# A change to a kernel

A Trainium2 kernel in raw Bass. Each change is traced through the code before it is run; then its result is given, and at the end why.

## The inputs

The reference program's inputs, by name, type and shape:

~~~text
x: float32 [4, 256, 128]
ctx_1024: float32 [4, 256, 128]
mask_Bx1xSxS2_fk1: float32 [4, 1, 256, 256]
mask_Bx1xSxS2_bf1: bool [4, 1, 256, 256]
L0_attn_w_q: float32 [128, 16, 64]
L0_attn_w_k: float32 [128, 16, 64]
L0_attn_w_v: float32 [128, 16, 64]
L0_attn_w_o: float32 [128, 16, 64]
L0_xattn_Wq: float32 [128, 128]
L0_xattn_Wk: float32 [128, 128]
L0_xattn_Wv: float32 [128, 128]
L0_ffn_rhs: float32 [128, 128]
L1_attn_in_proj_w: float32 [512, 128]
L1_attn_conv_w: float32 [256, 1, 4]
L1_attn_conv_b: float32 [256]
L1_attn_x_proj_w: float32 [40, 256]
L1_attn_dt_proj_w: float32 [256, 8]
L1_attn_dt_proj_b: float32 [256]
L1_attn_A_log: float32 [256, 16]
L1_attn_D: float32 [256]
L1_attn_out_proj_w: float32 [128, 256]
L1_attn_conv_b_w: float32 [256, 1, 4]
L1_attn_conv_b_b: float32 [256]
L1_attn_x_proj_b_w: float32 [40, 256]
L1_attn_dt_proj_b_w: float32 [256, 8]
L1_attn_dt_proj_b_b: float32 [256]
L1_attn_A_b_log: float32 [256, 16]
L1_attn_D_b: float32 [256]
L1_xattn_wq: float32 [128, 128]
L1_xattn_bq: float32 [128]
L1_xattn_wk: float32 [128, 128]
L1_xattn_bk: float32 [128]
L1_xattn_wv: float32 [128, 128]
L1_xattn_bv: float32 [128]
L1_xattn_wo: float32 [128, 128]
L1_xattn_bo: float32 [128]
L1_ffn_ln_gamma: float32 [128]
L1_ffn_ln_beta: float32 [128]
L1_ffn_fc1_q: int32 [128, 512]
L1_ffn_fc1_scales: float32 [1, 512]
L1_ffn_fc1_bias: float32 [512]
L1_ffn_fc2_q: int32 [512, 128]
L1_ffn_fc2_scales: float32 [4, 128]
L1_ffn_fc2_bias: float32 [128]
L2_attn_Wq: float32 [128, 128]
L2_attn_Wk: float32 [128, 128]
L2_attn_Wv: float32 [128, 128]
L2_attn_Wg: float32 [128, 128]
L2_attn_Wgk1: float32 [128, 16]
L2_attn_Wgk2: float32 [16, 128]
L2_attn_bgk2: float32 [128]
L2_attn_gamma: float32 [128]
L2_attn_beta: float32 [128]
L2_attn_Wout: float32 [128, 128]
L2_xattn_Wsym: float32 [1, 64]
L2_xattn_Wq: float32 [192, 128]
L2_xattn_bq: float32 [128]
L2_xattn_Wk: float32 [192, 128]
L2_xattn_bk: float32 [128]
L2_xattn_Wv: float32 [192, 128]
L2_xattn_bv: float32 [128]
L2_xattn_Wo: float32 [128, 128]
L2_xattn_bo: float32 [128]
L2_xattn_distance_scale: float32 [1]
L2_xattn_parity_strength: float32 [1]
L2_xattn_localization_length: float32 [1]
L2_ffn_router_w: float32 [8, 128]
L2_ffn_w_gate: float32 [8, 176, 128]
L2_ffn_w_up: float32 [8, 176, 128]
L2_ffn_w_down: float32 [8, 128, 176]
L3_attn_wq: float32 [128, 128]
L3_attn_bq: float32 [128]
L3_attn_wk: float32 [128, 128]
L3_attn_bk: float32 [128]
L3_attn_wv: float32 [128, 128]
L3_attn_bv: float32 [128]
L3_attn_wo: float32 [128, 128]
L3_attn_bo: float32 [128]
L3_attn_rot_cos: float32 [512, 4]
L3_attn_rot_sin: float32 [512, 4]
L3_xattn_Wq: float32 [128, 128]
L3_xattn_Wkv: float32 [16, 128]
L3_xattn_Wc: float32 [128, 128]
L3_ffn_wqkv: float32 [2, 128, 1536]
L3_ffn_q_scale: float32 [2, 64]
L3_ffn_k_scale: float32 [2, 64]
L3_ffn_wo: float32 [2, 512, 128]
L3_ffn_ln_g: float32 [2, 128]
L3_ffn_ln_b: float32 [2, 128]
L3_ffn_w1: float32 [2, 128, 682]
L3_ffn_b1: float32 [2, 682]
L3_ffn_w2: float32 [2, 341, 128]
L3_ffn_b2: float32 [2, 128]
~~~

## The kernel

This version passes the check below. Parts that the changes do not touch are left out, as marked.

~~~python
import math
from contextlib import ExitStack
import numpy as np
import concourse.bass as bass
from concourse import mybir
F32 = mybir.dt.float32
U32 = mybir.dt.uint32
U8 = mybir.dt.uint8
I32 = mybir.dt.int32
ACT = mybir.ActivationFunctionType
ALU = mybir.AluOpType
AX = mybir.AxisListType
P = 128
B = 4
S = 256
# ... lines 16 to 28 left out
        self.bank = [stack.enter_context(nc.psum_tensor(f"bank{i}", [P, HALF], F32)) for i in range(8)]
# ... lines 30 to 90 left out
def stream(K, tag, jobs, banks=8, dve_first=None, act_first=None, act_last=None, on_pool=None, on_sync=None, needs=None, pe_last=None):
# ... lines 92 to 97 left out
    with ExitStack() as stack:
        sem = Sems(nc, stack, tag)
        product_done = sem("product_done")
# ... lines 101 to 103 left out
        def _(pe):
            for j, (_, rows, products, _) in enumerate(jobs):
# ... lines 106 to 114 left out
                last.then_inc(product_done, 1)
# ... lines 116 to 118 left out
        def _(act):
            if act_first:
                act_first(act)
            for j, (eng, _, _, evacuate) in enumerate(jobs):
                if eng == "act":
                    act.wait_ge(product_done, j + 1)
# ... lines 125 to 136 left out
        def _(dve):
# ... lines 138 to 140 left out
            for j, (eng, _, _, evacuate) in enumerate(jobs):
                if eng == "dve":
                    dve.wait_ge(product_done, j + 1)
# ... lines 144 to 166 left out
def norm_of_centred(K, tag, banks, products=None, bias=None, inputs=None):
    nc, x = K.nc, K.x
    with ExitStack() as stack:
# ... lines 170 to 173 left out
        centred, squared, var_done = sem("centred"), sem("squared"), sem("var_done")
# ... lines 175 to 180 left out
        def _(pe):
# ... lines 182 to 191 left out
            for h in range(2):
                pe.wait_ge(squared, h + 1)
                nc.tensor.matmul(var_bank[h][:], K.w("average"), square[:, h], start=True, stop=True).then_inc(var_done, 1)
        @block.scalar
        def _(act):
            nc.scalar.preload_act_table_set(LN_EXP)
            if bias is not None:
                act.wait_ge(bias_done, 1)
                nc.scalar.activation(shift[:], bias_bank[:, 0:1], ACT.Copy).then_inc(shift_ready, 1)
                act.wait_ge(shift_ready, 1)
            for h in range(2):
                if products:
                    act.wait_ge(centred, h + 1)
                nc.scalar.activation(square[:, h], banks[h][:], ACT.Square, bias=0.0 if bias is None else shift[:]
                                     ).then_inc(squared, 1)
# ... lines 207 to 225 left out
def add_and_norm(K, tag, products=None, bias=None, y=None, add=None, inputs=None, result=None):
    nc, x = K.nc, K.x
    with ExitStack() as stack:
# ... lines 229 to 232 left out
        squared, var_done = sem("squared"), sem("var_done")
# ... lines 234 to 239 left out
        def _(pe):
# ... lines 241 to 250 left out
            for h in range(2):
                pe.wait_ge(squared, h + 1)
                nc.tensor.matmul(K.bank[4 + h][:], average, square[:, h], start=True, stop=True).then_inc(var_done, 1)
        @block.scalar
        def _(act):
            nc.scalar.preload_act_table_set(LN_EXP)
            for h in range(2):
                act.wait_ge(centred, h + 1)
                nc.scalar.activation(square[:, h], K.bank[2 + h][:], ACT.Square).then_inc(squared, 1)
# ... lines 260 to 292 left out
def attention(K, tag, H, DH, q, k, v, outT, mask, masked_from, batches=B, centre_ahead=False):
# ... lines 294 to 302 left out
    with ExitStack() as stack:
# ... lines 304 to 375 left out
        def _(act):
# ... lines 377 to 386 left out
            def take(i):
# ... lines 388 to 390 left out
                nc.scalar.activation(probsT[:, i % NT, 1], turned_bank[1][:, 0:WIDTH], ACT.Copy).then_inc(taken[1], 1)
# ... lines 392 to 453 left out
    K.shiftsT, K.nothing = sb("shiftsT", [P, 2, 2, 2, 64], BF16), sb("nothing", [P, 8])
# ... lines 455 to 463 left out
def attention8(K, tag, q, k, v, out, mask=None, maskT=None, regrouped=False):
# ... lines 465 to 470 left out
    with ExitStack() as stack:
# ... lines 472 to 666 left out
        def _(act):
            for b in range(B):
                for i in (2 * b, 2 * b + 1):
                    nc.scalar.activation(piece(i, 0), piece(i), ACT.Copy).then_inc(rounded, 1)
# ... lines 671 to 673 left out
                for i in (2 * b, 2 * b + 1):
                    act.wait_ge(less, i + 1)
                    nc.scalar.activation(piece(i, 1), left(i), ACT.Copy).then_inc(rounded2, 1)
# ... lines 677 to 681 left out
            def preload(p):
                n, t = divmod(p, 2)
                nc.scalar.activation(shifted_bank[2 * t + 1][:], flat_mask(n // NG8), ACT.Copy).then_inc(preloaded, 1)
            if masked:
                for b in range(B):
                    nc.scalar.activation(mask_parts[:, 0, b], flat_mask(b), ACT.Copy).then_inc(mask_rounded, 1)
                for b in range(B):
                    act.wait_ge(mask_less, b + 1)
                    nc.scalar.activation(mask_parts[:, 1, b], mask_rest[:, b], ACT.Copy).then_inc(mask_rounded2, 1)
# ... lines 691 to 694 left out
            def take_shifts(n):
# ... lines 696 to 698 left out
                nc.scalar.activation(shifts[:, n % 2], shifts_bank[:, 0:S], ACT.Copy).then_inc(shifts_taken, 1)
# ... lines 700 to 709 left out
            def gather(b):
# ... lines 711 to 713 left out
                nc.scalar.activation(gathered[:], out_bank[:], ACT.Copy).then_inc(out_gathered, 1)
# ... lines 715 to 818 left out
def copy_job(K, eng, rows, n, pairs, dst):
    def evacuate(bank):
        src = bank[0:rows, 0:n]
        if eng == "act":
            return K.nc.scalar.activation(dst, src, ACT.Copy)
# ... lines 824 to 828 left out
def L0_attn(K):
    nc, x = K.nc, K.x
    H, DH = 16, 64
# ... lines 832 to 880 left out
def L0_xattn(K):
# ... lines 882 to 885 left out
    with ExitStack() as stack:
# ... lines 887 to 892 left out
        with ExitStack() as inner:
            sem = Sems(nc, inner, "L0_xattn_project")
            product_done, turned_done, v_taken = sem("product_done"), sem("turned_done"), sem("v_taken")
# ... lines 896 to 905 left out
            def _(pe):
                for i, (src, w, ws, _, _, _) in enumerate(sides):
                    for h in range(2):
# ... lines 909 to 911 left out
                        last.then_inc(product_done, 1)
                pe.wait_ge(wv_ready, 1)
                for c4 in range(2):
# ... lines 915 to 919 left out
                    last.then_inc(product_done, 1)
            @block.scalar
            def _(act):
                for c4 in range(2):
                    act.wait_ge(product_done, 4 + c4 + 1)
                    nc.scalar.activation(v[:, 4 * c4:4 * c4 + 4, :], K.bank[2 * c4][:].rearrange(
                        "p (c d) -> p c d", c=4), ACT.Copy).then_inc(v_taken, 1)
            @block.vector
            def _(dve):
                chain = Chain(dve, own)
                for i, (_, _, _, cos, sin, dst) in enumerate(sides):
                    for h in range(2):
                        dve.wait_ge(product_done, 2 * i + h + 1)
# ... lines 933 to 952 left out
def L0_ffn(K):
# ... lines 954 to 956 left out
    with ExitStack() as stack:
# ... lines 958 to 967 left out
        stream(K, "L0_ffn_rows", [
            ("act", P, [(c * P, P, [(x[:, (4 * c4 + c) * P:(4 * c4 + c + 1) * P], ident)]) for c in range(4)],
             lambda bank, c4=c4: nc.scalar.activation(rows[:, 4 * c4:4 * c4 + 4, :],
                                                      bank[:].rearrange("p (c d) -> p c d", c=4), ACT.Copy))
# ... lines 972 to 989 left out
        stream(K, "L0_ffn_turn", [copy_job(K, "dve", P, P, [(wints[:], ident)], rhs[:])] + [
            ("act", P, [(c * P, P, [(ints[:, 4 * c4 + c, :], ident)]) for c in range(4)],
             lambda bank, c4=c4: nc.scalar.activation(halves(lhs)[c4], bank[:], ACT.Copy)) for c4 in range(2)])
# ... lines 993 to 1005 left out
def L1_attn(K):
# ... lines 1007 to 1011 left out
    with ExitStack() as stack:
# ... lines 1013 to 1024 left out
        with ExitStack() as prep:
# ... lines 1026 to 1034 left out
            with ExitStack() as inner:
# ... lines 1036 to 1066 left out
                def _(act):
                    for j in range(D_CONV):
                        nc.scalar.activation(turned_taps[:, j], ident, ACT.Copy, scale=W("conv_w1")[:, j:j + 1]
                                             ).then_inc(taps_ready, 1)
                    nc.scalar.activation(half_guard[:], K.w("guard"), ACT.Copy, scale=0.5)
                    for side in range(2):
                        for c in range(DC):
                            nc.scalar.activation(skip[:, side, c], ident, ACT.Copy, scale=W(f"D{side}")[:, c:c + 1])
# ... lines 1075 to 1088 left out
                    nc.scalar.activation(select[:], W("every32").unsqueeze(2).to_broadcast([P, 2 * D_STATE, P]), ACT.Copy)
# ... lines 1090 to 1229 left out
def scan_states(K, A, dt, after_dt, udt, rows, mirrored, select, half_guard, r, w, state, z, copied):
# ... lines 1231 to 1238 left out
    with ExitStack() as stack:
# ... lines 1240 to 1280 left out
        def _(act):
            def decay(g, c):
# ... lines 1283 to 1286 left out
                if g % (2 * D_STATE) == 0:
                    edge = two(a_bank[c][:])[:, :, (S - 1) * d:(S - 1) * d + 1]
                    nc.scalar.activation(edge, two(ident[:, 0:2]), ACT.Copy, scale=0.0)
# ... lines 1290 to 1301 left out
            def ratio(g):
                act.wait_ge(tanh_done, g + 1)
                nc.scalar.activation(r[:, g % NS], r[:, g % NS], ACT.Copy, scale=0.5, bias=0.5).then_inc(r_done, 1)
            def copy_C(g):
# ... lines 1306 to 1308 left out
                nc.scalar.activation(copied[:, g // 2 % 2], C_bank[:], ACT.Copy).then_inc(C_copied, 1)
# ... lines 1310 to 1380 left out
def L1_xattn(K):
# ... lines 1382 to 1384 left out
    with ExitStack() as stack:
# ... lines 1386 to 1404 left out
        def scale_maskT(act):
            act.wait_ge(mask_in, 32)
            nc.scalar.activation(maskT[:], maskT[:], ACT.Copy, scale=-1e9)
# ... lines 1408 to 1415 left out
def norm_core(K, tag, src, dst, scale=None, shift=None, dve_first=None, on_sync=None, pe_last=None):
    nc = K.nc
    with ExitStack() as stack:
# ... lines 1419 to 1421 left out
        centred, squared = sem("centred"), sem("squared")
# ... lines 1423 to 1426 left out
        def _(pe):
# ... lines 1428 to 1430 left out
            for h in range(2):
                pe.wait_ge(squared, h + 1)
# ... lines 1433 to 1436 left out
        def _(act):
            nc.scalar.preload_act_table_set(LN_EXP)
            for h in range(2):
                if src is not None:
                    act.wait_ge(centred, h + 1)
                nc.scalar.activation(square[:, h], K.bank[2 + h][:], ACT.Square).then_inc(squared, 1)
# ... lines 1443 to 1492 left out
def L2_attn(K):
# ... lines 1494 to 1497 left out
    with ExitStack() as stack:
# ... lines 1499 to 1512 left out
        with ExitStack() as inner:
            sem = Sems(nc, inner, "L2_attn_scan")
            act_own, soft_done, logged, decayed, cut = (sem(n) for n in ("act_own", "soft_done", "logged", "decayed", "cut"))
            product_done, product_read, state_done, added = (sem(n) for n in (
                "product_done", "product_read", "state_done", "added"))
# ... lines 1518 to 1521 left out
            bank_of = lambda side, i, h: ring[number[side, i, h] % len(ring)]
            block = inner.enter_context(nc.Block())
            @block.tensor
            def _(pe):
# ... lines 1526 to 1531 left out
                for side, i in order:
# ... lines 1533 to 1535 left out
                    for h in range(2):
# ... lines 1537 to 1539 left out
                        nc.tensor.matmul(bank_of(side, i, h)[:], W(name)[:, i * P:(i + 1) * P], halves(x)[h],
                                         start=True, stop=True).then_inc(product_done, 1)
# ... lines 1542 to 1553 left out
            def _(dve):
                def enter(i):
                    for h in range(2):
                        dve.wait_ge(product_done, number["k", i, h] + 1)
                        nc.vector.tensor_tensor(halves(kv[:, i % 2])[h], bank_of("k", i, h)[:], halves(v)[h], ALU.mult
                                                ).then_inc(product_read, 1)
                def weigh(i):
                    for h in range(2):
                        sh = halves(state[:, i % 2])[h]
                        dve.wait_ge(product_done, number["q", i, h] + 1)
                        nc.vector.tensor_tensor(sh, sh, bank_of("q", i, h)[:], ALU.mult).then_inc(product_read, 1)
# ... lines 1565 to 1636 left out
def L2_ffn(K):
# ... lines 1638 to 1642 left out
    with ExitStack() as stack:
# ... lines 1644 to 1656 left out
        with ExitStack() as inner:
# ... lines 1658 to 1718 left out
            def _(act):
                act.wait_ge(shifted, 1)
                nc.scalar.activation(probs[:], probs[:], ACT.Exp).then_inc(exp_done, 1)
                for j in range(EARLY):
                    act.wait_ge(up_done, j + 1)
                    nc.scalar.activation(ahead[:, j, 0], K.bank[3 * (j % 2)][:], ACT.Silu).then_inc(taken_ahead, 1)
                    nc.scalar.activation(ahead[:, j, 1], K.bank[3 * (j % 2) + 1][:], ACT.Copy).then_inc(taken_ahead, 1)
# ... lines 1726 to 1790 left out
def regroup(K, q, k, v, on_pool):
# ... lines 1792 to 1796 left out
    with ExitStack() as stack:
# ... lines 1798 to 1809 left out
        product_done, packed_act, packed_dve = sem("product_done"), sem("packed_by_act"), sem("packed_by_dve")
# ... lines 1811 to 1830 left out
        def _(pe):
            for n in order:
                if n != "v":
                    pe.wait_ge(turned, 1 + "kq".index(n))
                for fq in range(4):
# ... lines 1836 to 1839 left out
                    last.then_inc(product_done, 1)
# ... lines 1841 to 1860 left out
        def _(act):
            def pack(n, fq):
                act.wait_ge(product_done, 4 * order.index(n) + (fq | 1) + 1)
# ... lines 1864 to 1870 left out
            for i, n in enumerate("kqv"):
                act.wait_ge(select_done, 2 * i + 1)
                nc.scalar.activation(head_target(n, 0), head_source(n, 0), ACT.Copy).then_inc(heads_act, 1)
            act.wait_ge(v_done, 1)
            nc.scalar.activation(v[:, 0:4, :], K.bank[4][:].rearrange("p (c d) -> p c d", c=4), ACT.Copy)
        @block.vector
        def _(dve):
# ... lines 1878 to 1897 left out
            for n in "kq":
                for fq in (2, 3):
                    dve.wait_ge(product_done, 4 * order.index(n) + (fq | 1) + 1)
# ... lines 1901 to 1920 left out
def L3_xattn(K):
# ... lines 1922 to 1926 left out
    with ExitStack() as stack:
# ... lines 1928 to 1932 left out
        with ExitStack() as prep:
# ... lines 1934 to 2015 left out
            def _(act):
                def take_kv(i):
                    cs = kv_chunks[i]
                    act.wait_ge(kv_done, i + 1)
                    nc.scalar.activation(kv[:, cs[0]:cs[-1] + 1, :], kv_bank[i][:, 0:len(cs) * KV].rearrange(
                        "p (c d) -> p c d", d=KV), ACT.Copy).then_inc(kv_taken, 1)
                def take_turn(b):
                    act.wait_ge(turned, b + 1)
                    nc.scalar.activation(pickT[:, 2 * b:2 * b + 2, :], scores_bank[b][:].rearrange("p (c s) -> p c s", c=2),
                                         ACT.Copy).then_inc(turn_taken, 1)
                def take_keys(h):
                    act.wait_ge(keys_done, h + 1)
                    nc.scalar.activation(k[:, 0, h * HALF:(h + 1) * HALF], keys_bank[h][:], ACT.Copy)
                for h in range(2):
                    act.wait_ge(probe_done, h + 1)
                    nc.scalar.activation(halves(probe)[h], probe_bank[h][:], ACT.Copy).then_inc(probe_taken, 1)
# ... lines 2032 to 2057 left out
                pick_keys(1)
                for h in range(2):
                    dve.wait_ge(q_done, h + 1)
                    nc.vector.tensor_scalar(q[:, 0, h * HALF:(h + 1) * HALF], q_bank[h][:], 0.0, 1 / math.sqrt(DH8),
                                            ALU.add, ALU.mult).then_inc(q_taken, 1)
                pick_keys(2)
                pick_keys(3)
                dve.wait_ge(values_done, 2)
                nc.vector.tensor_copy(v[:].rearrange("p c (h d) -> p c h d", d=DH8),
                                      values_bank[:, 0:2 * B * DH8].rearrange("p (c d) -> p c d", d=DH8).unsqueeze(2
                                                                                                    ).to_broadcast(
                                          [P, 2 * B, H8, DH8]))
        attention8(K, "L3_xattn_core", q[:, 0], k[:, 0], v, outT)
        norm_of_centred(K, "L3_xattn_norm", K.bank[0:2], lambda h: [(0, HALF, [(W("wc"), halves(outT)[h])])])
def shift_tokens(K, tag, dst, on_act=None, on_sync=None):
    nc = K.nc
    xb, db = (t[:].rearrange("p (b s) -> p b s", b=B) for t in (K.x, dst))
    hp = P // 2
    with nc.Block() as block:
        @block.vector
        def _(dve):
            nc.vector.tensor_copy(dst[0:hp], K.x[0:hp])
        @block.gpsimd
        def _(pool):
            nc.gpsimd.memset(db[hp:, :, 0:1], 0.0)
            nc.gpsimd.tensor_copy(db[hp:, :, 1:], xb[hp:, :, 0:S - 1])
        if on_act:
            @block.scalar
            def _(act):
                on_act(act)
        if on_sync:
            @block.sync
            def _(sp):
                on_sync(sp)
def add_to_x(K, tag, products, bias=None, on_sync=None):
    nc = K.nc
    stream(K, tag, [
        ("dve", P, [(0, HALF, products(h))],
         lambda bank, h=h: nc.vector.scalar_tensor_tensor(out=halves(K.x)[h], in0=bank[:],
                                                          scalar=0.0 if bias is None else bias, in1=halves(K.x)[h],
                                                          op0=ALU.add, op1=ALU.add)) for h in range(2)],
        on_sync=on_sync)
def L3_ffn(K, layer):
    nc, x = K.nc, K.x
    tag = f"L3_ffn{layer}"
    H, DH = 8, 64
    NG = H // 2
    HM = 3
    K.use_weights(tag)
    W = lambda n: K.w(f"{tag}.{n}")
    with ExitStack() as stack:
        def sb(name, shape, scope=stack):
            return scope.enter_context(nc.sbuf_tensor(f"{tag}_{name}", shape, F32))
        if layer == 0:
            K.x0 = K.stack.enter_context(nc.sbuf_tensor("x_before_local", [P, T], F32))
        shifted = sb("shifted", [P, T])
        outT = sb("outT", [P, NG, T])
        keep_x = (lambda act: nc.scalar.activation(K.x0[:], x[:], ACT.Copy)) if layer == 0 else None
        shift_tokens(K, tag + "_shift", shifted, on_act=keep_x, on_sync=K.fetch_next)
        with ExitStack() as attn:
            q, k = sb("q", [P, NG, T], attn), sb("k", [P, NG, T], attn)
            v = sb("v", [P, 2 * B, H * DH], attn)
            with ExitStack() as inner:
                sem = Sems(nc, inner, tag + "_qkv")
                own, table_ready, product_done, squared, rotated = (sem(n) for n in (
                    "dve_own", "table_ready", "product_done", "squared", "rotated"))
                added, bounded, act_own, rooted = (sem(n) for n in ("added", "bounded", "act_own", "rooted"))
                normed, turned, v_taken, turns_taken = (sem(n) for n in ("normed", "turned", "v_taken", "turns_taken"))
                TILES, HEADS, DEEP = 2 * B, 2 * H, DH // 2
                table = sb("table", [P, 2, 2, 2, DH], inner)
                square = sb("square", [P, 2, 2 * HALF], inner)
                part = sb("part", [P, 2, 2, 2 * HALF], inner)
                rows = sb("rows", [P, 2, 2 * HALF], inner)
                norm = sb("norm", [P, 2, HEADS], inner)
                heads = lambda ap: ap.rearrange("p (h d) -> p h d", d=DH)
                bank_of = lambda t, n: K.bank[3 * (t % 2) + n]
                turn_bank = K.bank[6:8]
                block = inner.enter_context(nc.Block())
                @block.tensor
                def _(pe):
# ... lines 2138 to 2143 stand in the diff
                            last = nc.tensor.matmul(bank_of(t, n)[:], shifted[:, t * P:(t + 1) * P], weights[n],
                                                    start=True, stop=True)
                            last.then_inc(product_done, 1)
                    products(0)
                    for t in range(TILES):
                        if t + 1 < TILES:
                            products(t + 1)
                        pe.wait_ge(normed, t + 1)
                        for side in range(2):
                            if t >= 1:
                                pe.wait_ge(turns_taken, 2 * (t - 1) + side + 1)
                            for g in range(NG):
                                at = side * HALF + g * P
                                last = nc.tensor.matmul(turn_bank[side][:, g * P:(g + 1) * P], rows[:, t % 2, at:at + P],
                                                        K.w("ident"), start=True, stop=True)
                            last.then_inc(turned, 1)
                @block.scalar
                def _(act):
                    nc.scalar.preload_act_table_set(LN_EXP)
                    def squares(t):
                        for side in range(2):
                            act.wait_ge(product_done, 3 * t + side + 1)
                            if t >= 2:
                                act.wait_ge(bounded, t - 1)
                            nc.scalar.activation(square[:, t % 2, side * HALF:(side + 1) * HALF], bank_of(t, side)[:],
                                                 ACT.Square).then_inc(squared, 1)
                    def roots(t):
                        act.wait_ge(bounded, t + 1)
# ... lines 2172 to 2189 stand in the diff
                    base = W("angles").rearrange("p (s n c d) -> p s n c d", s=2, n=2, c=2)
                    scales = W("scale_rows").rearrange("p (s d) -> p s d", s=2)
                    for side in range(2):
                        for n in range(2):
                            nc.vector.scalar_tensor_tensor(
                                out=table[:, side, n], in0=base[:, side, n], scalar=(8.0, 1.0)[side],
                                in1=scales[:, side].unsqueeze(1).to_broadcast([P, 2, DH]), op0=ALU.mult, op1=ALU.mult
                                ).then_inc(table_ready, 1)
                    dve.wait_ge(table_ready, 4)
                    def norms(t):
                        dve.wait_ge(rooted, t + 1)
                        dve.wait_ge(added, t + 1)
                        if t >= 2:
                            dve.wait_ge(turned, 2 * (t - 1))
                        nc.vector.tensor_tensor(heads(rows[:, t % 2]), heads(part[:, t % 2, 0]),
                                                norm[:, t % 2].unsqueeze(2).to_broadcast([P, HEADS, DH]), ALU.mult
# ... lines 2206 to 2212 stand in the diff
                                last = nc.vector.tensor_tensor(
# ... lines 2214 to 2219 stand in the diff
                            norms(t - 1)
                    norms(TILES - 1)
                @block.gpsimd
                def _(pool):
                    for t in range(TILES):
                        pool.wait_ge(rotated, t + 1)
                        straight, crossed = heads(part[:, t % 2, 0]), heads(part[:, t % 2, 1])
                        for lo, hi in ((0, DEEP), (DEEP, DH)):
                            other = slice(DEEP, DH) if lo == 0 else slice(0, DEEP)
                            last = nc.gpsimd.tensor_tensor(straight[:, :, lo:hi], straight[:, :, lo:hi],
                                                           crossed[:, :, other], ALU.add)
                        last.then_inc(added, 1)
            attention(K, tag + "_core", H, DH, q, k, v, outT,
                      mask=K.w("band").rearrange("p (c m) -> p c m", c=2), masked_from=(0, 0))
        add_to_x(K, tag + "_attn_add", lambda h: [(W("wo")[:, g * P:(g + 1) * P], outT[:, g, h * HALF:(h + 1) * HALF])
                                                  for g in range(NG)])
        shift_tokens(K, tag + "_shift2", shifted)
        norm_core(K, tag + "_pre", shifted, shifted, W("ln_g"), W("ln_b"))
        with ExitStack() as ff:
            hidden, gelu = sb("hidden", [P, HM, T], ff), sb("gelu", [P, HM, T], ff)
            at = lambda h: slice(h * HALF, (h + 1) * HALF)
            w1 = lambda m: W("w1")[:, m * P:(m + 1) * P]
            stream(K, tag + "_gates", [
                ("act", P, [(0, HALF, [(w1(HM + m), halves(shifted)[h])])],
                 lambda bank, m=m, h=h: nc.scalar.activation(gelu[:, m, at(h)], bank[:], ACT.Gelu,
                                                             bias=W("b1")[:, HM + m:HM + m + 1]))
                for m in range(HM) for h in range(2)])
            stream(K, tag + "_up", [
                ("dve", P, [(0, HALF, [(w1(m), halves(shifted)[h])])],
                 lambda bank, m=m, h=h: nc.vector.scalar_tensor_tensor(
                     out=hidden[:, m, at(h)], in0=bank[:], scalar=W("b1")[:, m:m + 1], in1=gelu[:, m, at(h)],
                     op0=ALU.add, op1=ALU.mult)) for m in range(HM) for h in range(2)])
            down = lambda h: [(W("w2")[:, m * P:(m + 1) * P], hidden[:, m, at(h)]) for m in range(HM)]
            add_to_x(K, tag + "_ff_add", down, W("b2"), on_sync=K.next_arrived if layer == 0 else None)
        if layer == 1:
            add_and_norm(K, tag + "_norm", y=halves(K.x0), result=K.dram["out"])
STAGES = {"L0_attn": L0_attn, "L0_xattn": L0_xattn, "L0_ffn": L0_ffn, "L1_attn": L1_attn,
          "L1_xattn": L1_xattn, "L1_ffn": L1_ffn, "L2_attn": L2_attn, "L2_xattn": L2_xattn,
          "L2_ffn": L2_ffn, "L3_attn": L3_attn, "L3_xattn": L3_xattn,
          "L3_ffn0": lambda K: L3_ffn(K, 0), "L3_ffn1": lambda K: L3_ffn(K, 1)}
def decoder(nc, dram, fields, stages):
    with ExitStack() as stack:
        K = Core(nc, stack, dram, fields, stages)
        K.result_out = stack.enter_context(nc.semaphore("result_out"))
        K.arrived = {n: stack.enter_context(nc.semaphore("arrived_" + n)) for n in (
            "first_tokens", "last_tokens", "first_wqk", "last_wqk", "wv", "const")}
        Sems.start(nc)
        for tag in stages:
            STAGES[tag](K)
def constants():
    f = np.float32
    row, col = np.arange(P)[:, None], np.arange(S)[None, :]
    c = {"ident": np.eye(P, dtype=f), "average": np.full((P, P), 1 / P, f),
         "centre": np.eye(P, dtype=f) - np.full((P, P), 1 / P, f),
         "eps": np.full((P, 1), EPS, f), "ones_row": np.ones((1, P), f),
         "minus_rows": np.concatenate([np.repeat(np.where(np.arange(P) % 64 // 3 == t, -1, 0).astype(f)[:, None], P, 1)
                                       for t in range(2)], 1),
         "first_rows": np.where(row % 32 < 16, 1, 0).astype(f), "last_rows": np.where(row % 32 < 16, 0, 1).astype(f),
         "sums_of_first": np.where((row == col[:, 0:P] + 16) & (col[:, 0:P] % 32 < 16), 1, 0).astype(f),
         "sums_of_last": np.where((row == col[:, 0:P] - 16) & (col[:, 0:P] % 32 >= 16), 1, 0).astype(f),
         "guard": np.full((P, 1), -math.log(GUARD), f)}
    c["band"] = np.concatenate([np.where((col <= row + sc * P) & (col >= row + sc * P - 64), 0, MASKED).astype(f)
                                for sc in range(2)], 1)
    return c
def local_angles():
    f = np.float32
    half_idx = np.arange(0, 64, 2, dtype=f)
    inv_freq = f(1.0) / f(10000.0) ** (half_idx / f(64))
    t = np.arange(S, dtype=f)
    freqs = (t[:, None] * inv_freq[None, :]).astype(np.float64)
    base = (half_idx + f(0.4 * 64)) / f(1.4 * 64)
    scale = base[None, :] ** ((t - S // 2) / f(32.0))[:, None]
    sign = np.repeat(np.array([-1, 1], f), 32)
    tables = []
    for side, sc in (("q", scale), ("k", f(1.0) / scale)):
        for n, fn, sg in (("cos", np.cos, 1), ("sin", np.sin, sign)):
            one = np.concatenate([fn(freqs).astype(f) * sc] * 2, 1) * sg
            one = one.astype(f)[:, np.arange(64) ^ (0 if n == "cos" else 32)]
            tables.append(chunks(one))
    return np.concatenate(tables, 1)
# ... lines 2300 to 2309 left out
    for side, sc in (("q", scale), ("k", f(1.0) / scale)):
# ... lines 2311 to 2402 left out
        ).astype(np.float32) for f4 in range(4)], 1)
# ... lines 2404 to 2464 left out
~~~

## The check

Each version is built for the chip and then run in the instruction-level simulator with its race detector on. The run must end, and the outputs must be finite and agree with the reference within bounds. A version can fail by a data race, a semaphore race, a deadlock, NaN or inf, wrong values, a read of memory that it has not written, or a refusal by the build. The simulator fills memory that was never written with NaN and refuses most reads of bytes that still belong to an earlier tile.

## Change 1, to the kernel above

~~~diff
--- before.py
+++ after.py
@@ -2138,6 +2138,7 @@
                     def products(t):
                         if t >= 2:
                             pe.wait_ge(rotated, t - 1)
+                            pe.wait_ge(squared, 2 * (t - 1))
                             pe.wait_ge(v_taken, t - 1)
                         weights = (W("wqk")[:, 0:HALF], W("wqk")[:, HALF:2 * HALF], W("wv"))
                         for n in range(3):
@@ -2172,18 +2173,22 @@
                         nc.scalar.activation(norm[:, t % 2], norm[:, t % 2], ACT.Ln).then_inc(act_own, 1)
                         act.wait_ge(act_own, t + 1)
                         nc.scalar.activation(norm[:, t % 2], norm[:, t % 2], ACT.Exp, scale=-0.5).then_inc(rooted, 1)
-                    squares(0)
-                    for t in range(TILES):
-                        act.wait_ge(product_done, 3 * t + 3)
-                        nc.scalar.activation(v[:, t], bank_of(t, 2)[:], ACT.Copy).then_inc(v_taken, 1)
-                        roots(t)
-                        if t + 1 < TILES:
-                            squares(t + 1)
+                    def take_turned(t):
                         for side in range(2):
                             act.wait_ge(turned, 2 * t + side + 1)
                             nc.scalar.activation((q, k)[side][:, :, t * P:(t + 1) * P],
                                                  turn_bank[side][:].rearrange("p (g s) -> p g s", g=NG), ACT.Copy
                                                  ).then_inc(turns_taken, 1)
+                    squares(0)
+                    for t in range(TILES):
+                        act.wait_ge(product_done, 3 * t + 3)
+                        nc.scalar.activation(v[:, t], bank_of(t, 2)[:], ACT.Copy).then_inc(v_taken, 1)
+                        if t + 1 < TILES:
+                            squares(t + 1)
+                        roots(t)
+                        if t >= 1:
+                            take_turned(t - 1)
+                    take_turned(TILES - 1)
                 @block.vector
                 def _(dve):
                     chain = Chain(dve, own)
@@ -2206,7 +2211,7 @@
                                                 ).then_inc(normed, 1)
                     for t in range(TILES):
                         for side in range(2):
-                            dve.wait_ge(squared, 2 * t + side + 1)
+                            dve.wait_ge(product_done, 3 * t + side + 1)
                             if t >= 2:
                                 dve.wait_ge(normed, t - 1)
                             for n in range(2):
@@ -2214,6 +2219,7 @@
                                     heads(part[:, t % 2, n, side * HALF:(side + 1) * HALF]), heads(bank_of(t, side)[:]),
                                     table[:, side, n, t % 2].unsqueeze(1).to_broadcast([P, H, DH]), ALU.mult)
                         last.then_inc(rotated, 1)
+                        dve.wait_ge(squared, 2 * t + 2)
                         chain.link(nc.vector.tensor_reduce(norm[:, t % 2], heads(square[:, t % 2]), AX.X, ALU.add))
                         nc.vector.tensor_scalar(norm[:, t % 2], norm[:, t % 2], 1e-24, None, ALU.max).then_inc(bounded, 1)
                         if t >= 1:
~~~

### Trace

1. The hunks in order.
 - PE `products(t)`: adds `pe.wait_ge(squared, 2 * (t - 1))` for t >= 2, ahead of reusing banks 3*(t%2)+0..2.
 - ACT: the turn copies become `take_turned(t)`, run one trip late. `squares(t + 1)` moves ahead of `roots(t)`. Touches `square`, `norm`, banks 0-5, banks 6 and 7, `q`, `k`, `turns_taken`.
 - DVE product reads: `squared` 2t+side+1 becomes `product_done` 3t+side+1, guarding reads of `bank_of(t, side)`.
 - DVE: adds `dve.wait_ge(squared, 2 * t + 2)` before the reduction of `square[:, t % 2]`.

2. PE bank reuse. For t=2, banks 0-2 hold tile 0. The waits are rotated >= 1, squared >= 2, v_taken >= 1. `squares(0)` gives exactly two increments and the v copy gives one. `rotated` sits on the last of tile 0's four DVE products. At t=7 the waits are 6, 12, 6, which cover tile 5 in banks 3-5. ACT and DVE completions are each covered, so overwriting an unread bank closes on these three waits together.

3. Can the reordered ACT queue deadlock? First trips: ACT runs squares(0) and the v copy at product_done 3, then squares(1) at 4 and 5. PE issues `products(1)` before its normed wait, so these are met. `roots(0)` needs bounded 1, which needs squared 2: met. DVE trip 1 needs product_done 4 and 5 and squared 4, sets bounded 2, then `norms(0)` needs rooted 1 and added 1. That gives normed 1, turned 2, and PE moves to `products(2)`.

4. ACT trip 1: v at product_done 6, squares(2) at 7 and 8 with bounded >= 1, roots(1) at bounded 2, then take_turned(0) at turned 1 and 2. PE's turns of tile 1 need normed 2. DVE trip 2 supplies it after product_done 7 and 8, squared 6 and rooted 2. They also need turns_taken 1 and 2, from take_turned(0). No link in that chain points back. Middle trip 4: squares(5) needs product_done 16 and 17, which PE issues after turning tile 3; that needs normed 4, from DVE trip 4 with rooted 4, set in ACT trip 3. It also needs turns_taken 5 and 6 for tile 2, taken at the end of ACT trip 3. Last trip 7: no squares, roots(7) at bounded 8, take_turned(6), then take_turned(7) at turned 15 and 16 after norms(7). The queues drain.

5. Buffers with two slots. `square[:, t % 2]`: squares(2) waits bounded >= 1, after the reduction of tile 0; squares(7) waits 6, after tile 5. The reduction of tile t follows squared 2t+2, so both halves are written. `norm` slot 0: DVE overwrites it for tile 2 after `norms(0)` was issued on its own strict FIFO, and that op waited rooted 1. Its completion is also required by `dve.wait_ge(normed, t - 1)` at t=2, value 1. `part` slot 0 closes on the same normed 1, whose op waited added 1 for Pool. `rows` slot 0 at norms(2) waits turned 2. Each reuse has its wait.

6. Turn banks 6 and 7: PE writes tile 1, side 0 after turns_taken 1 and side 1 after 2. ACT reads at turned 2t+side+1. The later copy changes timing only; at t=7 PE needs 13 and 14, delivered by take_turned(6) in ACT trip 7, before ACT waits for turned 15. Writer and reader still alternate per bank.

7. Are the first product reads ordered with the squares? ACT waits `product_done, 3 * t + side + 1`, then activates from `bank_of(t, side)[:]` with `ACT.Square`. DVE now waits the same `product_done` value and reads `heads(bank_of(t, side)[:])`. At t=0, side 0 both wait for 1 and read the whole of bank 0 on all 128 partitions. The earlier `squared` wait at this place made DVE start after ACT's read had completed.

8. Does another wait separate them? Before DVE's four tile 0 products there is only `table_ready`, 4, its own semaphore. ACT's squares(0) waits for nothing from DVE. For t=2, ACT waits bounded >= 1 and DVE waits normed >= 1; neither names the other's read of bank 0 for tile 2. The new squared 2t+2 wait stands after the products and the `rotated` increment, so it orders the reduction alone. The pair stays unordered for both sides of all eight tiles.

9. Both accesses are reads, so no byte is at risk of a write race. The Trainium skill's PSUM page nevertheless counts ScalarE-read with VectorE-read on one bank and quadrant as a collision, with wrong data for the colliding readers. Here bank and all four quadrants match, and both engines can be released by one matmul increment. The suspicion stands as a PSUM bank conflict. Whether the detector reports read against read is not printed.

10. The waits and slot reuse hold and no cycle exists. The one fault is the removed ACT-to-DVE order on `bank_of(t, side)`, first met at tile 0 or 1. The forecast is a bank conflict; the remaining doubt is the detector's treatment of two reads.

Verdict before the run: it fails with a data race (chance of passing: 27 in 100).

### Result

The version failed with a data race.

~~~text
PsumBankConflict: PSUM bank conflict (core 0): Activation READ(bank0) and the earlier DVE READ(bank0) both use PSUM bank 0, partitions 0-31, and nothing orders them: the earlier instruction is DVE instruction #1557 and engine Activation is only synchronized with DVE instructions through #1551.
Prior Instruction I-14143 : DVE TensorTensor out=[dt.float32@L3_ffn0_part_set+1024:[[4096, 128], [1, 512]]] in=[dt.float32@bank0_set:[[512, 128], [1, 512]], dt.float32@L3_ffn0_table_set+128:[[512, 128], [0, 8], [1, 64]]] op=AluOpType.mult 
Current Instruction I-14011 : ACT Activation wait:S[L3_ffn0_qkv_product_done]>=1 out=[dt.float32@L3_ffn0_square_set:[[2048, 128], [1, 512]]] in=[dt.float32@bank0_set:[[512, 128], [1, 512]], 0, 1, 0] func=ActivationFunctionType.Square  update:S[L3_ffn0_qkv_squared]++1
~~~

## Trying a fix

Steps 7 to 9 found this. In the message, I-14011 is `squares(0)`, side 0, released by `product_done` >= 1; DVE #1557 (I-14143) is the n=1 product of tile 0, side 0. Both read `bank0`. Restoring the `squared` wait before the products orders each pair.

~~~diff
--- before.py
+++ after.py
@@ -2212,5 +2212,5 @@
                     for t in range(TILES):
                         for side in range(2):
-                            dve.wait_ge(product_done, 3 * t + side + 1)
+                            dve.wait_ge(squared, 2 * t + side + 1)
                             if t >= 2:
                                 dve.wait_ge(normed, t - 1)
~~~

ACT increments `squared` in order, so 2t+side+1 puts each square's read before both DVE products, and it follows the matmul too. ACT issues `squares(t + 1)` before `roots(t)`, and `squares(t)` needs only `bounded` t-1, so no cycle forms. The later wait for 2t+2 becomes redundant but harmless. The delayed turn copies keep their counts. The remaining risk is a second fault that the conflict hid. Chance of passing: 94 in 100.

The patched version passed the check.

The run confirms that the restored wait cures the fault in the simulator; the patched version was not run on a chip. The delayed turn copies and the early squares stay. Given up is the release of DVE's products by `product_done`, which leaves both added `squared` waits redundant. The forecast's "needs only `bounded` t-1" is false: `squares(t)` also waits for `product_done` 3t+side+1, and for `bounded` only from t=2.

## Why change 1 failed

The deciding rule is in the message and in the Trainium skill's PSUM page: two engines on one bank and quadrant need an order, reads against reads included. In the kernel before the change, `dve.wait_ge(squared, 2 * t + side + 1)` gave it.

A chip would be harmed whenever the reads overlap: the PSUM page measured ScalarE-read with VectorE-read as `PSUM_COLLISION`, status 1004, mostly with wrong data. This kernel was not run on one.

The trace in hindsight. The forecast before the first run was right. Step 7 decided it by matching the two `product_done` values and noting the lost `squared` order; step 8 found no other wait between the engines. The recounts hold: `products(7)` waits for 6, 12 and 6, and turning tile 4 needs turns_taken 7 and 8, as turning tile 3 needs 5 and 6. The result settles the doubt of steps 9 and 10: the detector does report a read against a read. It also settles step 10's "tile 0 or 1": the reported pair is tile 0, side 0. The patched version passed with the reordered ACT queue in place, which agrees with steps 3 to 6.

To carry over. When a change lets a second engine read a PSUM bank on the producer's semaphore instead of after the first reader, check that some wait still orders the two reads in each bank and quadrant, even though neither writes.
